# A change to a kernel

A Trainium2 kernel in Tile. Each change is traced through the code before it is run; then its result is given, and at the end why.

## The kernel

This version passes the check below.

~~~python
from contextlib import ExitStack
import concourse.bass as bass
import concourse.tile as tile
from concourse import mybir
from concourse.masks import make_identity
from concourse._compat import with_exitstack
F32 = mybir.dt.float32
F32R = mybir.dt.float32r
BF16 = mybir.dt.bfloat16
I32 = mybir.dt.int32
U16 = mybir.dt.uint16
AF = mybir.ActivationFunctionType
ALU = mybir.AluOpType
AX = mybir.AxisListType
P = 128
HEADS = 8
HD = 32
GROUP = 4
N_KINDS = 4
EPS = 1e-5
SLOPE = 0.2
NEG_INF = -9000000000000000.0
MASKED = -1e30
FLOOR = 1e28
@with_exitstack
def gnn_kernel(
    ctx: ExitStack,
    tc: tile.TileContext,
    x: bass.AP,
    adj: bass.AP,
    wq: bass.AP,
    bq: bass.AP,
    wk: bass.AP,
    bk: bass.AP,
    wv: bass.AP,
    bv: bass.AP,
    wo: bass.AP,
    bo: bass.AP,
    a_0: bass.AP,
    a_1: bass.AP,
    a_2: bass.AP,
    a_3: bass.AP,
    out: bass.AP,
):
    nc = tc.nc
    B, N, D = x.shape
    NT = N // P
    NC = D // P
    SCALE = HD ** (-0.5)
    HALF = 512
    PAIR = 2
    W = PAIR * P
    LAG = NT + 1
    const = ctx.enter_context(tc.tile_pool(name="const", bufs=1))
    graph = ctx.enter_context(tc.tile_pool(name="graph", bufs=2))
    keys = ctx.enter_context(tc.tile_pool(name="keys", bufs=1))
    work = ctx.enter_context(tc.tile_pool(name="work", bufs=2))
    ptp = ctx.enter_context(tc.tile_pool(name="ptp", bufs=4))
    dram = ctx.enter_context(tc.tile_pool(name="dram", bufs=2, space=bass.MemoryType.DRAM))
    small = ctx.enter_context(tc.tile_pool(name="small", bufs=4))
    ps_s = ctx.enter_context(tc.tile_pool(name="ps_s", bufs=1, space=bass.MemoryType.PSUM))
    ps_e = ctx.enter_context(tc.tile_pool(name="ps_e", bufs=2, space=bass.MemoryType.PSUM))
    ps_tr = ctx.enter_context(tc.tile_pool(name="ps_tr", bufs=2, space=bass.MemoryType.PSUM))
    ps_acc = ctx.enter_context(tc.tile_pool(name="ps_acc", bufs=2, space=bass.MemoryType.PSUM))
    ident = const.tile([P, P], F32, name="ident")
    make_identity(nc, ident)
    bq_t = const.tile([P, NC], F32, name="bq_t")
    bk_t = const.tile([P, NC], F32, name="bk_t")
    a_t = const.tile([P, NC, N_KINDS], F32, name="a_t")
    with nc.allow_non_contiguous_dma(reason="a few hundred elements, once"):
        nc.sync.dma_start(out=bq_t, in_=bq.rearrange("(c p) -> p c", p=P))
        nc.sync.dma_start(out=bk_t, in_=bk.rearrange("(c p) -> p c", p=P))
        for k, a in enumerate((a_0, a_1, a_2, a_3)):
            nc.sync.dma_start(out=a_t[:, :, k], in_=a.rearrange("(c p) o -> p (c o)", p=P))
    bv_t = const.tile([P, D], F32, name="bv_t")
    bo_t = const.tile([P, D], F32, name="bo_t")
    nc.sync.dma_start(out=bv_t, in_=bv.partition_broadcast(P))
    nc.sync.dma_start(out=bo_t, in_=bo.partition_broadcast(P))
    def transposed_weight(w, name):
        rows = work.tile([P, NC, D], F32, tag="p", name=f"{name}_rows", bufs=3)
        nc.sync.dma_start(out=rows, in_=w.rearrange("(c p) f -> p c f", p=P))
        wt = const.tile([P, NC, D], F32, name=name)
        tr = ps_tr.tile([P, 4, P], F32, tag="tr", name=f"{name}_tr")
        for fc in range(NC):
            for oc in range(NC):
                nc.tensor.transpose(tr[:, fc * NC + oc, :], rows[:, oc, fc * P : (fc + 1) * P], ident)
        nc.vector.tensor_copy(wt.rearrange("p c f -> p (c f)"), tr.rearrange("p c f -> p (c f)"))
        return wt
    wqT = transposed_weight(wq, "wqT")
    wkT = transposed_weight(wk, "wkT")
    wvT = transposed_weight(wv, "wvT")
    woT = transposed_weight(wo, "woT")
    def norm_of(mv, n, tag):
        g = nc.gpsimd
        shape = [P, n]
        ve = small.tile(shape, F32, tag=f"ve{tag}")
        g.tensor_scalar(ve, mv[:, :, 1], EPS, None, ALU.add)
        half = small.tile(shape, F32, tag=f"half{tag}")
        g.tensor_scalar(half, ve, -0.5, None, ALU.mult)
        first = small.tile(shape, I32, tag=f"first{tag}")
        g.tensor_scalar(first, ve.bitcast(I32), -0.5, float(0x5F3759DF), ALU.mult, ALU.add)
        r = small.tile(shape, F32, tag=f"r{tag}")
        g.tensor_copy(r, first.bitcast(F32))
        for _ in range(4):
            sq = small.tile(shape, F32, tag=f"sq{tag}")
            g.tensor_tensor(sq, r, r, ALU.mult)
            g.tensor_tensor(sq, sq, half, ALU.mult)
            g.tensor_scalar(sq, sq, 1.5, None, ALU.add)
            g.tensor_tensor(r, r, sq, ALU.mult)
        shift = small.tile(shape, F32, tag=f"shift{tag}")
        g.tensor_tensor(shift, mv[:, :, 0], r, ALU.mult)
        g.tensor_scalar(shift, shift, -1.0, None, ALU.mult)
        return r, shift
    def stats_of(xt, mv):
        st = small.tile([P, nc.vector.BN_STATS_DIM], F32, tag="bnst")
        nc.vector.bn_stats(out=st, in_=xt)
        nc.vector.bn_aggr(out=mv, in_=st)
    qds, kds, vs, keysets = {}, {}, {}, {}
    class Pair:
        def __init__(self, b, i):
            self.b, self.i = b, i
            self.cols = slice(i * W, (i + 1) * W)
        def load(self):
            self.x = work.tile([P, PAIR, D], F32, tag="xin")
            nc.sync.dma_start(
                out=self.x, in_=x[self.b, self.cols, :].rearrange("(t p) d -> p t d", p=P)
            )
        def stats(self):
            if self.i == 0:
                b = self.b
                qds[b] = dram.tile([NC, GROUP, 2, HD, N], F32, tag="qd", name=f"qd_{b}")
                kds[b] = dram.tile([NC, GROUP, 2, 2, HD, N], F32, tag="kd", name=f"kd_{b}")
                vs[b] = graph.tile([P, NT, D], F32, tag="v", name=f"v_{b}")
            mv = small.tile([P, PAIR, nc.vector.BN_AGGR_DIM], F32, tag="mv0")
            for t in range(PAIR):
                stats_of(self.x[:, t, :], mv[:, t, :])
            self.norm = norm_of(mv, PAIR, "0")
        def normed(self):
            r, shift = self.norm
            self.h = work.tile([P, PAIR, D], F32, tag="h0", bufs=1)
            for t in range(PAIR):
                nc.scalar.activation(
                    self.h[:, t, :], self.x[:, t, :], AF.Relu,
                    bias=shift[:, t : t + 1], scale=r[:, t : t + 1],
                )
        def turn(self):
            tr = ps_acc.tile([P, NC, PAIR, P], F32, tag="acc", name="trn0")
            for c in range(NC):
                for t in range(PAIR):
                    nc.tensor.transpose(tr[:, c, t, :], self.h[:, t, c * P : (c + 1) * P], ident)
            self.hT = work.tile([P, NC, W], F32, tag="hT")
            nc.scalar.copy(self.hT, tr.rearrange("p c t n -> p c (t n)"))
        def project(self, oc, which):
            wT, bias = ((wkT, bk_t), (wqT, bq_t))[which]
            ps = ps_acc.tile([P, W], F32, tag="acc", name="proj")
            for fc in range(NC):
                nc.tensor.matmul(
                    ps,
                    lhsT=wT[:, fc, oc * P : (oc + 1) * P],
                    rhs=self.hT[:, fc, :],
                    start=(fc == 0),
                    stop=(fc == NC - 1),
                )
            hi = work.tile([P, W], F32R, tag="hi")
            lo = work.tile([P, W], F32R, tag="lo")
            nc.scalar.activation(hi, ps, AF.Identity, bias=bias[:, oc : oc + 1])
            nc.vector.scalar_tensor_tensor(
                lo, ps, bias[:, oc : oc + 1], hi.bitcast(F32), ALU.add, ALU.subtract
            )
            for part, src in enumerate((hi, lo)):
                rows = src.bitcast(F32)
                if which == 0:
                    for twice in range(2):
                        nc.sync.dma_start(out=kds[self.b][oc, :, part, twice, :, self.cols], in_=rows)
                else:
                    nc.sync.dma_start(out=qds[self.b][oc, :, part, :, self.cols], in_=rows)
        def values(self):
            ps = ps_acc.tile([P, PAIR, D], F32, tag="acc", name="vproj")
            for t in range(PAIR):
                for fc in range(NC):
                    nc.tensor.matmul(
                        ps[:, t, :],
                        lhsT=self.hT[:, fc, t * P : (t + 1) * P],
                        rhs=wvT[:, fc, :],
                        start=(fc == 0),
                        stop=(fc == NC - 1),
                    )
            nc.vector.tensor_tensor(
                vs[self.b][:, self.i * PAIR : (self.i + 1) * PAIR, :],
                ps,
                bv_t.unsqueeze(1).to_broadcast([P, PAIR, D]),
                ALU.add,
            )
    def load_key(b, h):
        kt = keys.tile([P, N], F32R, tag=f"k{h}", name=f"k{h}_{b}")
        nc.sync.dma_start(
            out=kt.bitcast(F32),
            in_=kds[b][h // GROUP, h % GROUP].rearrange("l w d n -> (l w d) n"),
        )
        keysets.setdefault(b, {})[h] = kt
    h1s, h1Ts = {}, {}
    class Attend:
        def __init__(self, b, t):
            self.b, self.t = b, t
            self.rows = slice(t * P, (t + 1) * P)
            self.probs, self.turned = {}, {}
        def load(self):
            self.qt = work.tile([P, HEADS, P], F32R, tag="qt")
            for twice in range(2):
                nc.sync.dma_start(
                    out=self.qt[twice * 2 * HD : (twice + 1) * 2 * HD].bitcast(F32),
                    in_=qds[self.b].rearrange("c r l d n -> (l d) (c r) n")[:, :, self.rows],
                )
            self.adj = work.tile([P, N], I32, tag="adj")
            nc.sync.dma_start(out=self.adj, in_=adj[self.b, self.rows, :])
            self.xb = work.tile([P, D], F32, tag="xb")
            nc.sync.dma_start(out=self.xb, in_=x[self.b, self.rows, :])
        def mask(self):
            code = work.tile([P, N], BF16, tag="code0", bufs=1)
            nc.gpsimd.tensor_scalar(code, self.adj, 5.0, -1.0, ALU.min, ALU.max)
            nc.gpsimd.tensor_tensor(self.xb, self.xb, bo_t, ALU.add)
            self.neg = work.tile([P, N], BF16, tag="neg")
            nc.vector.tensor_scalar(self.neg, code, 0.0, MASKED, ALU.is_equal, ALU.mult)
            self.sums = small.tile([P, HEADS], F32, tag="sums")
            self.oT = work.tile([P, NC, P], F32, tag="oT")
        def scores(self, h):
            self.ps = ps_s.tile([P, N], F32, tag="s", name="s")
            for nh in range(N // HALF):
                cols = slice(nh * HALF, (nh + 1) * HALF)
                nc.tensor.matmul(
                    self.ps[:, cols],
                    lhsT=self.qt[:, h, :],
                    rhs=keysets[self.b][h][:, cols],
                    start=True,
                    stop=True,
                )
        def softmax_max(self, h):
            p = work.tile([P, N], F32, tag="p", bufs=3)
            self.nmx = small.tile([P, 1], F32, tag="nmx")
            nc.vector.tensor_tensor_reduce(
                out=p, in0=self.ps, in1=self.neg, scale=-SCALE, scalar=FLOOR,
                op0=ALU.add, op1=ALU.min, accum_out=self.nmx,
            )
            self.probs[h] = p
        def softmax_exp(self, h):
            p = self.probs[h]
            nc.scalar.activation(
                p, p, AF.Exp, bias=self.nmx, scale=-1.0, accum_out=self.sums[:, h : h + 1]
            )
        def turn(self, h, half):
            if half == 0:
                self.turned[h] = ptp.tile([P, NT, P], F32, tag="pT", name="pT")
            turn_half(self.probs[h], self.turned[h], half)
        def reciprocals(self, g):
            rec = small.tile([P, GROUP], F32, tag="rec")
            nc.vector.tensor_scalar(rec, self.sums[:, g * GROUP : (g + 1) * GROUP], 1e-30, None, ALU.max)
            nc.vector.reciprocal(rec, rec)
            wide = work.tile([P, GROUP, HD], F32, tag="wide", bufs=1)
            nc.vector.tensor_copy(wide, rec.unsqueeze(2).to_broadcast([P, GROUP, HD]))
            tr = ps_acc.tile([P, P], F32, tag="acc", name="trr")
            nc.tensor.transpose(tr, wide.rearrange("p g d -> p (g d)"), ident)
            self.recT = work.tile([P, P], F32, tag="recT", bufs=1)
            nc.scalar.copy(self.recT, tr)
        def combine(self, g):
            heads = range(g * GROUP, (g + 1) * GROUP)
            self.o = ps_acc.tile([P, P], F32, tag="acc", name="o")
            for j in range(NT):
                for h in heads:
                    r = slice((h % GROUP) * HD, (h % GROUP + 1) * HD)
                    nc.tensor.matmul(
                        self.o[r, :],
                        lhsT=vs[self.b][:, j, h * HD : (h + 1) * HD],
                        rhs=self.turned[h][:, j, :],
                        start=(j == 0),
                        stop=(j == NT - 1),
                    )
        def combined(self, g):
            nc.vector.tensor_tensor(self.oT[:, g, :], self.o, self.recT, ALU.mult)
        def output(self):
            self.y = ps_acc.tile([P, D], F32, tag="acc", name="y")
            for g in range(NC):
                nc.tensor.matmul(
                    self.y, lhsT=self.oT[:, g, :], rhs=woT[:, g, :], start=(g == 0), stop=(g == NC - 1)
                )
        def residual(self):
            if self.t == 0:
                h1s[self.b] = graph.tile([P, NT, D], F32, tag="h1", name=f"h1_{self.b}")
                h1Ts[self.b] = graph.tile([P, NC, N], F32, tag="h1T", name=f"h1T_{self.b}")
            self.x1 = work.tile([P, D], F32, tag="x1")
            nc.vector.tensor_tensor(self.x1, self.y, self.xb, ALU.add)
            mv = small.tile([P, 1, nc.vector.BN_AGGR_DIM], F32, tag="mv1")
            stats_of(self.x1, mv[:, 0, :])
            self.norm = norm_of(mv, 1, "1")
            if self.t == 0:
                x1ds[self.b] = dram.tile([N, D], F32, tag="x1d", name=f"x1d_{self.b}", bufs=3)
            nc.sync.dma_start(out=x1ds[self.b][self.rows, :], in_=self.x1)
        def normed(self):
            r, shift = self.norm
            nc.scalar.activation(
                h1s[self.b][:, self.t, :], self.x1, AF.Relu, bias=shift[:, 0:1], scale=r[:, 0:1]
            )
        def turn_normed(self):
            tr = ps_acc.tile([P, NC, P], F32, tag="acc", name="trn")
            for c in range(NC):
                nc.tensor.transpose(tr[:, c, :], h1s[self.b][:, self.t, c * P : (c + 1) * P], ident)
            nc.scalar.copy(h1Ts[self.b][:, :, self.rows], tr)
    x1ds = {}
    def turn_half(p, pT, half):
        tr = ps_tr.tile([P, 4, P], F32, tag="tr", name="trp")
        for j in range(4):
            jj = half * 4 + j
            nc.tensor.transpose(tr[:, j, :], p[:, jj * P : (jj + 1) * P], ident)
        nc.scalar.copy(pT[:, half * 4 : half * 4 + 4, :], tr)
    class Edges:
        def __init__(self, b, t):
            self.b, self.t = b, t
            self.rows = slice(t * P, (t + 1) * P)
        def load(self):
            self.adj = work.tile([P, N], I32, tag="adj")
            nc.sync.dma_start(out=self.adj, in_=adj[self.b, self.rows, :])
        def prepare(self):
            self.code = work.tile([P, N], BF16, tag="code1")
            nc.gpsimd.tensor_scalar(self.code, self.adj, 5.0, 0.0, ALU.min, ALU.max)
            self.ha = work.tile([P, NC, N_KINDS, P], F32, tag="ha")
            for c in range(NC):
                nc.gpsimd.tensor_tensor(
                    self.ha[:, c],
                    h1Ts[self.b][:, c, self.rows].unsqueeze(1).to_broadcast([P, N_KINDS, P]),
                    a_t[:, c, :].unsqueeze(2).to_broadcast([P, N_KINDS, P]),
                    ALU.mult,
                )
            self.sel = work.tile([P, N], F32, tag="sel")
            nc.gpsimd.memset(self.sel, NEG_INF)
        def kind(self, k):
            self.is_k = work.tile([P, N], U16, tag="is_k")
            nc.vector.tensor_scalar(self.is_k, self.code, float(k + 1), None, ALU.is_equal)
        def score(self, step, c):
            k, nh = divmod(step, 2)
            cols = slice(nh * HALF, (nh + 1) * HALF)
            if c == 0:
                self.e = ps_e.tile([P, HALF], F32, tag="e", name="e")
            nc.tensor.matmul(
                self.e,
                lhsT=self.ha[:, c, k, :],
                rhs=h1Ts[self.b][:, c, cols],
                start=(c == 0),
                stop=(c == NC - 1),
            )
            if c == NC - 1:
                self.done = (self.e, self.is_k, cols)
        def select(self):
            e, is_k, cols = self.done
            nc.vector.copy_predicated(self.sel[:, cols], is_k[:, cols], e)
        def leak(self):
            self.leaked = work.tile([P, N], F32, tag="leaked", bufs=1)
            nc.vector.scalar_tensor_tensor(
                self.leaked, self.sel, SLOPE, self.sel, ALU.mult, ALU.max
            )
        def softmax_max(self):
            top = small.tile([P, 1], F32, tag="top")
            nc.vector.tensor_reduce(top, self.sel, AX.X, ALU.max, negate=True)
            self.nmx = small.tile([P, 1], F32, tag="nmx1")
            nc.vector.scalar_tensor_tensor(self.nmx, top, SLOPE, top, ALU.mult, ALU.min)
        def softmax_exp(self):
            self.total = small.tile([P, 1], F32, tag="total")
            nc.scalar.activation(
                self.sel, self.leaked, AF.Exp, bias=self.nmx, scale=1.0, accum_out=self.total
            )
            self.x1 = work.tile([P, D], F32, tag="x1b")
            nc.sync.dma_start(out=self.x1, in_=x1ds[self.b][self.rows, :])
        def turn(self, half):
            if half == 0:
                self.pT = ptp.tile([P, NT, P], F32, tag="pT1", name="pT1", bufs=1)
            turn_half(self.sel, self.pT, half)
        def gather(self):
            self.o = ps_acc.tile([P, D], F32, tag="acc", name="o1")
            for j in range(NT):
                nc.tensor.matmul(
                    self.o, lhsT=self.pT[:, j, :], rhs=h1s[self.b][:, j, :],
                    start=(j == 0), stop=(j == NT - 1),
                )
        def store(self):
            rec = small.tile([P, 1], F32, tag="rec1")
            nc.vector.reciprocal(rec, self.total)
            ot = work.tile([P, D], F32, tag="ot")
            nc.vector.scalar_tensor_tensor(ot, self.o, rec, self.x1, ALU.mult, ALU.add)
            nc.sync.dma_start(out=out[self.b, self.rows, :], in_=ot)
    def attend_of(s):
        return Attend(*divmod(s, NT)) if 0 <= s < B * NT else None
    def edges_of(s):
        s -= LAG
        return Edges(*divmod(s, NT)) if 0 <= s < B * NT else None
    N_PAIRS = NT // PAIR
    STEPS = HEADS
    with tc.manual_schedule():
        for i in range(N_PAIRS):
            pair = Pair(0, i)
            pair.load()
            pair.stats()
            pair.normed()
            pair.turn()
            for oc in range(NC):
                for which in range(2):
                    pair.project(oc, which)
            pair.values()
        for h in range(HEADS):
            load_key(0, h)
        was, edge_was = None, None
        now, edge = attend_of(0), None
        now.load()
        now.mask()
        for s in range(B * NT + LAG + 1):
            b, t = divmod(s, NT)
            nxt, edge_nxt = attend_of(s + 1), edges_of(s + 1)
            pair = Pair(b + 1, t - 1) if b + 1 < B and 1 <= t <= N_PAIRS else None
            for h in range(STEPS):
                if now:
                    now.scores(h)
                    if t == NT - 1 and b + 1 < B:
                        load_key(b + 1, h)
                if edge and h % 2 == 0:
                    edge.kind(h // 2)
                if h == 0 and edge_was:
                    edge_was.select()
                if h > 0 and edge:
                    edge.select()
                if h == 1 and was:
                    was.combined(1)
                if now:
                    now.softmax_max(h)
                if h == 0 and edge_was:
                    edge_was.leak()
                if h == 1 and edge_was:
                    edge_was.softmax_max()
                turning = (now, h - 1) if h else (was, HEADS - 1)
                if turning[0]:
                    turning[0].turn(turning[1], 0)
                if edge:
                    edge.score(h, 0)
                if h == 0 and was:
                    was.reciprocals(1)
                if h == 1 and was:
                    was.output()
                if h == 3 and edge_was:
                    edge_was.turn(1)
                if h == 4 and now:
                    now.reciprocals(0)
                if h == 5 and was:
                    was.turn_normed()
                if pair and h == 4:
                    pair.turn()
                if pair and h == 6:
                    pair.project(0, 1)
                if pair and h == 7:
                    pair.project(1, 1)
                if turning[0]:
                    turning[0].turn(turning[1], 1)
                if now:
                    now.softmax_exp(h)
                if edge:
                    edge.score(h, 1)
                if h == 1 and edge_was:
                    edge_was.softmax_exp()
                if h == 0 and was:
                    was.combine(1)
                if h == 2 and edge_was:
                    edge_was.turn(0)
                if h == 3 and edge_was:
                    edge_was.gather()
                if h == 4 and now:
                    now.combine(0)
                if h == 4 and was:
                    was.normed()
                if pair and h == 5:
                    pair.project(0, 0)
                if pair and h == 6:
                    pair.project(1, 0)
                if pair and h == 7:
                    pair.values()
                if h == 2 and was:
                    was.residual()
                if h == 4 and edge_was:
                    edge_was.store()
                if h == 5 and now:
                    now.combined(0)
                if pair and h == 0:
                    pair.load()
                if pair and h == 1:
                    pair.stats()
                if pair and h == 3:
                    pair.normed()
                if h == 2:
                    if nxt:
                        nxt.load()
                    if edge_nxt:
                        edge_nxt.load()
                if h == 6 and nxt:
                    nxt.mask()
                if h == 6 and edge_nxt:
                    edge_nxt.prepare()
            was, now = now, nxt
            edge_was, edge = edge, edge_nxt
_INS = [
    "x", "adj",
    "L0_gnn_Wq", "L0_gnn_bq", "L0_gnn_Wk", "L0_gnn_bk", "L0_gnn_Wv", "L0_gnn_bv", "L0_gnn_Wo", "L0_gnn_bo",
    "L1_gnn_a_0", "L1_gnn_a_1", "L1_gnn_a_2", "L1_gnn_a_3",
]
def kernel(**inputs):
    import numpy as np
    import concourse.bacc as bacc
    from concourse.bass_utils import run_bass_kernel_spmd
    nc = bacc.Bacc("TRN2", target_bir_lowering=False, num_devices=1)
    arrays, args = {}, []
    for name in _INS:
        a = np.ascontiguousarray(inputs[name])
        arrays[f"in_{name}"] = a
        args.append(nc.dram_tensor(f"in_{name}", a.shape, mybir.dt.from_np(a.dtype), kind="ExternalInput").ap())
    shape = inputs["x"].shape
    args.append(nc.dram_tensor("out_0", shape, F32, kind="ExternalOutput").ap())
    with tile.TileContext(nc) as tc:
        gnn_kernel(tc, *args)
    r = run_bass_kernel_spmd(nc, [arrays], core_ids=[0])
    return r.results[0]["out_0"]
~~~

## The check

Each version is built for the chip and then run in the instruction-level simulator with its race detector on. The run must end, and the outputs must be finite and agree with the reference within bounds. A version can fail by a data race, a semaphore race, a deadlock, NaN or inf, wrong values, a read of memory that it has not written, or a refusal by the build. The simulator fills memory that was never written with NaN and refuses most reads of bytes that still belong to an earlier tile. Tile gives a tile its slot at its first write; tiles of one tag take their slots in the order in which the code first writes them, while other ready work may be reordered; a deadlock over slots is found when the kernel is built.

## Change 1, to the kernel above

~~~diff
--- before.py
+++ after.py
@@ -48,9 +48,8 @@
     NC = D // P
     SCALE = HD ** (-0.5)
     HALF = 512
-    PAIR = 2
-    W = PAIR * P
     LAG = NT + 1
+    LEAD = NT + 1
     const = ctx.enter_context(tc.tile_pool(name="const", bufs=1))
     graph = ctx.enter_context(tc.tile_pool(name="graph", bufs=2))
     keys = ctx.enter_context(tc.tile_pool(name="keys", bufs=1))
@@ -101,7 +100,7 @@
         g.tensor_scalar(first, ve.bitcast(I32), -0.5, float(0x5F3759DF), ALU.mult, ALU.add)
         r = small.tile(shape, F32, tag=f"r{tag}")
         g.tensor_copy(r, first.bitcast(F32))
-        for _ in range(4):
+        for _ in range(3):
             sq = small.tile(shape, F32, tag=f"sq{tag}")
             g.tensor_tensor(sq, r, r, ALU.mult)
             g.tensor_tensor(sq, sq, half, ALU.mult)
@@ -116,43 +115,52 @@
         nc.vector.bn_stats(out=st, in_=xt)
         nc.vector.bn_aggr(out=mv, in_=st)
     qds, kds, vs, keysets = {}, {}, {}, {}
-    class Pair:
-        def __init__(self, b, i):
-            self.b, self.i = b, i
-            self.cols = slice(i * W, (i + 1) * W)
+    class Piece:
+        def __init__(self, b, first, n=1):
+            self.b, self.first, self.n = b, first, n
+            self.cols = slice(first * P, (first + n) * P)
+            self.tags = ("xin", "h0", "hT", "hi", "lo") if n == 1 else ("sel", "p", "ha", "qt", "adj")
+        def buffer(self, i, shape, dtype=F32, bufs=2):
+            return work.tile(shape, dtype, tag=self.tags[i], name=self.tags[i], bufs=bufs)
         def load(self):
-            self.x = work.tile([P, PAIR, D], F32, tag="xin")
+            self.x = self.buffer(0, [P, self.n, D])
             nc.sync.dma_start(
                 out=self.x, in_=x[self.b, self.cols, :].rearrange("(t p) d -> p t d", p=P)
             )
         def stats(self):
-            if self.i == 0:
-                b = self.b
-                qds[b] = dram.tile([NC, GROUP, 2, HD, N], F32, tag="qd", name=f"qd_{b}")
-                kds[b] = dram.tile([NC, GROUP, 2, 2, HD, N], F32, tag="kd", name=f"kd_{b}")
-                vs[b] = graph.tile([P, NT, D], F32, tag="v", name=f"v_{b}")
-            mv = small.tile([P, PAIR, nc.vector.BN_AGGR_DIM], F32, tag="mv0")
-            for t in range(PAIR):
+            mv = small.tile([P, self.n, nc.vector.BN_AGGR_DIM], F32, tag=f"mv0{self.n}")
+            for t in range(self.n):
                 stats_of(self.x[:, t, :], mv[:, t, :])
-            self.norm = norm_of(mv, PAIR, "0")
+            self.norm = norm_of(mv, self.n, f"0{self.n}")
         def normed(self):
             r, shift = self.norm
-            self.h = work.tile([P, PAIR, D], F32, tag="h0", bufs=1)
-            for t in range(PAIR):
+            self.h = self.buffer(1, [P, self.n, D], bufs=2 if self.n == 1 else 3)
+            for t in range(self.n):
                 nc.scalar.activation(
                     self.h[:, t, :], self.x[:, t, :], AF.Relu,
                     bias=shift[:, t : t + 1], scale=r[:, t : t + 1],
                 )
         def turn(self):
-            tr = ps_acc.tile([P, NC, PAIR, P], F32, tag="acc", name="trn0")
+            self.hT = self.buffer(2, [P, NC, self.n * P])
             for c in range(NC):
-                for t in range(PAIR):
-                    nc.tensor.transpose(tr[:, c, t, :], self.h[:, t, c * P : (c + 1) * P], ident)
-            self.hT = work.tile([P, NC, W], F32, tag="hT")
-            nc.scalar.copy(self.hT, tr.rearrange("p c t n -> p c (t n)"))
-        def project(self, oc, which):
+                if c == 0 or self.n > 1:
+                    tr = ps_acc.tile([P, NC if self.n == 1 else self.n, P], F32, tag="acc", name="trn0")
+                for t in range(self.n):
+                    nc.tensor.transpose(
+                        tr[:, c if self.n == 1 else t, :], self.h[:, t, c * P : (c + 1) * P], ident
+                    )
+                if self.n > 1:
+                    nc.scalar.copy(self.hT[:, c, :], tr.rearrange("p t n -> p (t n)"))
+            if self.n == 1:
+                nc.scalar.copy(self.hT, tr)
+        def project(self, which, oc):
             wT, bias = ((wkT, bk_t), (wqT, bq_t))[which]
-            ps = ps_acc.tile([P, W], F32, tag="acc", name="proj")
+            b, w = self.b, self.n * P
+            if b not in kds:
+                kds[b] = dram.tile([NC, GROUP, 2, 2, HD, N], F32, tag="kd", name=f"kd_{b}")
+            if b not in qds and which == 1:
+                qds[b] = dram.tile([NC, GROUP, 2, HD, N], F32, tag="qd", name=f"qd_{b}")
+            ps = ps_acc.tile([P, w], F32, tag="acc", name="proj")
             for fc in range(NC):
                 nc.tensor.matmul(
                     ps,
@@ -161,8 +169,9 @@
                     start=(fc == 0),
                     stop=(fc == NC - 1),
                 )
-            hi = work.tile([P, W], F32R, tag="hi")
-            lo = work.tile([P, W], F32R, tag="lo")
+            bufs = 4 if self.n == 1 else 2
+            hi = self.buffer(3, [P, w], F32R, bufs)
+            lo = self.buffer(4, [P, w], F32R, bufs)
             nc.scalar.activation(hi, ps, AF.Identity, bias=bias[:, oc : oc + 1])
             nc.vector.scalar_tensor_tensor(
                 lo, ps, bias[:, oc : oc + 1], hi.bitcast(F32), ALU.add, ALU.subtract
@@ -171,26 +180,24 @@
                 rows = src.bitcast(F32)
                 if which == 0:
                     for twice in range(2):
-                        nc.sync.dma_start(out=kds[self.b][oc, :, part, twice, :, self.cols], in_=rows)
+                        nc.sync.dma_start(out=kds[b][oc, :, part, twice, :, self.cols], in_=rows)
                 else:
-                    nc.sync.dma_start(out=qds[self.b][oc, :, part, :, self.cols], in_=rows)
+                    nc.sync.dma_start(out=qds[b][oc, :, part, :, self.cols], in_=rows)
         def values(self):
-            ps = ps_acc.tile([P, PAIR, D], F32, tag="acc", name="vproj")
-            for t in range(PAIR):
+            b = self.b
+            if b not in vs:
+                vs[b] = graph.tile([P, NT, D], F32, tag="v", name=f"v_{b}")
+            for t in range(self.n):
+                ps = ps_acc.tile([P, D], F32, tag="acc", name="vproj")
                 for fc in range(NC):
                     nc.tensor.matmul(
-                        ps[:, t, :],
+                        ps,
                         lhsT=self.hT[:, fc, t * P : (t + 1) * P],
                         rhs=wvT[:, fc, :],
                         start=(fc == 0),
                         stop=(fc == NC - 1),
                     )
-            nc.vector.tensor_tensor(
-                vs[self.b][:, self.i * PAIR : (self.i + 1) * PAIR, :],
-                ps,
-                bv_t.unsqueeze(1).to_broadcast([P, PAIR, D]),
-                ALU.add,
-            )
+                nc.vector.tensor_tensor(vs[b][:, self.first + t, :], ps, bv_t, ALU.add)
     def load_key(b, h):
         kt = keys.tile([P, N], F32R, tag=f"k{h}", name=f"k{h}_{b}")
         nc.sync.dma_start(
@@ -204,13 +211,14 @@
             self.b, self.t = b, t
             self.rows = slice(t * P, (t + 1) * P)
             self.probs, self.turned = {}, {}
-        def load(self):
+        def load_queries(self):
             self.qt = work.tile([P, HEADS, P], F32R, tag="qt")
             for twice in range(2):
                 nc.sync.dma_start(
                     out=self.qt[twice * 2 * HD : (twice + 1) * 2 * HD].bitcast(F32),
                     in_=qds[self.b].rearrange("c r l d n -> (l d) (c r) n")[:, :, self.rows],
                 )
+        def load(self):
             self.adj = work.tile([P, N], I32, tag="adj")
             nc.sync.dma_start(out=self.adj, in_=adj[self.b, self.rows, :])
             self.xb = work.tile([P, D], F32, tag="xb")
@@ -255,8 +263,10 @@
             rec = small.tile([P, GROUP], F32, tag="rec")
             nc.vector.tensor_scalar(rec, self.sums[:, g * GROUP : (g + 1) * GROUP], 1e-30, None, ALU.max)
             nc.vector.reciprocal(rec, rec)
-            wide = work.tile([P, GROUP, HD], F32, tag="wide", bufs=1)
-            nc.vector.tensor_copy(wide, rec.unsqueeze(2).to_broadcast([P, GROUP, HD]))
+            self.wide = work.tile([P, GROUP, HD], F32, tag="wide", bufs=1)
+            nc.vector.tensor_copy(self.wide, rec.unsqueeze(2).to_broadcast([P, GROUP, HD]))
+        def turn_reciprocals(self):
+            wide = self.wide
             tr = ps_acc.tile([P, P], F32, tag="acc", name="trr")
             nc.tensor.transpose(tr, wide.rearrange("p g d -> p (g d)"), ident)
             self.recT = work.tile([P, P], F32, tag="recT", bufs=1)
@@ -372,9 +382,10 @@
             if half == 0:
                 self.pT = ptp.tile([P, NT, P], F32, tag="pT1", name="pT1", bufs=1)
             turn_half(self.sel, self.pT, half)
-        def gather(self):
-            self.o = ps_acc.tile([P, D], F32, tag="acc", name="o1")
-            for j in range(NT):
+        def gather(self, half):
+            if half == 0:
+                self.o = ps_acc.tile([P, D], F32, tag="acc", name="o1")
+            for j in range(half * NT // 2, (half + 1) * NT // 2):
                 nc.tensor.matmul(
                     self.o, lhsT=self.pT[:, j, :], rhs=h1s[self.b][:, j, :],
                     start=(j == 0), stop=(j == NT - 1),
@@ -390,34 +401,42 @@
     def edges_of(s):
         s -= LAG
         return Edges(*divmod(s, NT)) if 0 <= s < B * NT else None
-    N_PAIRS = NT // PAIR
-    STEPS = HEADS
+    def piece_of(s):
+        s += LEAD
+        return Piece(*divmod(s, NT)) if s < B * NT else None
     with tc.manual_schedule():
-        for i in range(N_PAIRS):
-            pair = Pair(0, i)
-            pair.load()
-            pair.stats()
-            pair.normed()
-            pair.turn()
-            for oc in range(NC):
-                for which in range(2):
-                    pair.project(oc, which)
-            pair.values()
+        first = [Piece(0, 0, 4), Piece(0, 4, 4), Piece(1, 0)]
+        for piece in first:
+            piece.load()
+        for piece in first:
+            piece.stats()
+            piece.normed()
+        for piece in first:
+            piece.turn()
+            for which in range(2):
+                for oc in range(NC):
+                    piece.project(which, oc)
+            piece.values()
+        now, edge, piece = attend_of(0), None, piece_of(0)
+        now.load_queries()
         for h in range(HEADS):
             load_key(0, h)
-        was, edge_was = None, None
-        now, edge = attend_of(0), None
         now.load()
         now.mask()
+        piece.load()
+        was, edge_was, piece_was = None, None, None
         for s in range(B * NT + LAG + 1):
             b, t = divmod(s, NT)
-            nxt, edge_nxt = attend_of(s + 1), edges_of(s + 1)
-            pair = Pair(b + 1, t - 1) if b + 1 < B and 1 <= t <= N_PAIRS else None
-            for h in range(STEPS):
+            nxt, edge_nxt, piece_nxt = attend_of(s + 1), edges_of(s + 1), piece_of(s + 1)
+            for h in range(HEADS):
                 if now:
                     now.scores(h)
                     if t == NT - 1 and b + 1 < B:
                         load_key(b + 1, h)
+                if h == 0 and was:
+                    was.reciprocals(1)
+                if h == 4 and now:
+                    now.reciprocals(0)
                 if edge and h % 2 == 0:
                     edge.kind(h // 2)
                 if h == 0 and edge_was:
@@ -426,80 +445,83 @@
                     edge.select()
                 if h == 1 and was:
                     was.combined(1)
+                if h == 5 and now:
+                    now.combined(0)
                 if now:
                     now.softmax_max(h)
-                if h == 0 and edge_was:
-                    edge_was.leak()
-                if h == 1 and edge_was:
-                    edge_was.softmax_max()
-                turning = (now, h - 1) if h else (was, HEADS - 1)
-                if turning[0]:
-                    turning[0].turn(turning[1], 0)
+                turning, th = (now, h - 1) if h else (was, HEADS - 1)
+                if turning:
+                    turning.turn(th, 0)
                 if edge:
                     edge.score(h, 0)
                 if h == 0 and was:
-                    was.reciprocals(1)
+                    was.turn_reciprocals()
                 if h == 1 and was:
                     was.output()
+                if h == 2 and piece_was:
+                    piece_was.project(1, 1)
                 if h == 3 and edge_was:
-                    edge_was.turn(1)
+                    edge_was.turn(0)
                 if h == 4 and now:
-                    now.reciprocals(0)
-                if h == 5 and was:
-                    was.turn_normed()
-                if pair and h == 4:
-                    pair.turn()
-                if pair and h == 6:
-                    pair.project(0, 1)
-                if pair and h == 7:
-                    pair.project(1, 1)
-                if turning[0]:
-                    turning[0].turn(turning[1], 1)
+                    now.turn_reciprocals()
+                if h == 5 and edge_was:
+                    edge_was.gather(0)
+                if h == 6 and edge_was:
+                    edge_was.gather(1)
+                    edge_was.store()
+                if h == 7 and piece:
+                    piece.project(0, 1)
+                if turning:
+                    turning.turn(th, 1)
                 if now:
                     now.softmax_exp(h)
                 if edge:
                     edge.score(h, 1)
-                if h == 1 and edge_was:
-                    edge_was.softmax_exp()
                 if h == 0 and was:
                     was.combine(1)
-                if h == 2 and edge_was:
-                    edge_was.turn(0)
+                if h == 1 and piece_was:
+                    piece_was.project(1, 0)
+                if h == 2 and piece_was:
+                    piece_was.values()
                 if h == 3 and edge_was:
-                    edge_was.gather()
+                    edge_was.turn(1)
                 if h == 4 and now:
                     now.combine(0)
-                if h == 4 and was:
+                if h == 5 and piece:
+                    piece.turn()
+                if h == 6 and piece:
+                    piece.project(0, 0)
+                if h == 7 and was:
+                    was.turn_normed()
+                if h == 0 and edge_was:
+                    edge_was.leak()
+                if h == 1 and was:
+                    was.residual()
+                if h == 2 and edge_was:
+                    edge_was.softmax_max()
+                    edge_was.softmax_exp()
+                if h == 2 and piece:
+                    piece.stats()
+                if h == 4 and piece:
+                    piece.normed()
+                if h == 6 and was:
                     was.normed()
-                if pair and h == 5:
-                    pair.project(0, 0)
-                if pair and h == 6:
-                    pair.project(1, 0)
-                if pair and h == 7:
-                    pair.values()
-                if h == 2 and was:
-                    was.residual()
-                if h == 4 and edge_was:
-                    edge_was.store()
-                if h == 5 and now:
-                    now.combined(0)
-                if pair and h == 0:
-                    pair.load()
-                if pair and h == 1:
-                    pair.stats()
-                if pair and h == 3:
-                    pair.normed()
                 if h == 2:
                     if nxt:
                         nxt.load()
                     if edge_nxt:
                         edge_nxt.load()
+                    if piece_nxt:
+                        piece_nxt.load()
+                if h == 5 and nxt:
+                    nxt.load_queries()
                 if h == 6 and nxt:
                     nxt.mask()
                 if h == 6 and edge_nxt:
                     edge_nxt.prepare()
             was, now = now, nxt
             edge_was, edge = edge, edge_nxt
+            piece_was, piece = piece, piece_nxt
 _INS = [
     "x", "adj",
     "L0_gnn_Wq", "L0_gnn_bq", "L0_gnn_Wk", "L0_gnn_bk", "L0_gnn_Wv", "L0_gnn_bv", "L0_gnn_Wo", "L0_gnn_bo",
~~~

### Trace

1. Hunks in order.
 - Constants: `PAIR`, `W` go; `LEAD = NT + 1` comes.
 - `norm_of`: four Newton rounds become three.
 - `Pair` becomes `Piece(b, first, n)`. With n=1 it uses tags xin, h0, hT, hi, lo; with n=4 it borrows sel, p, ha, qt, adj. The `qds`, `kds`, `vs` tiles are created lazily.
 - `project(which, oc)`: argument order swapped.
 - `Attend.load` split into `load_queries` and `load`; `reciprocals` split from `turn_reciprocals`.
 - `gather(half)`: one PSUM accumulation over two calls.
 - Prologue: two pieces of four tiles, plus `Piece(1, 0)`.
 - Loop: placement of nearly every stage, and `piece`/`piece_was`.

2. Sizes. `turn_half` fills two halves of four, so NT=8 and N=1024. The weight `tr` takes NC*NC=4 blocks, so NC=2 and D=256. LAG=LEAD=9. B is not printed; `Piece(1, 0)` needs B of at least 2.

3. Do three Newton rounds suffice? The magic-constant seed is within about 3.4%. Each round squares the error times 1.5: 1.7e-3, 4.7e-6, then about 3e-11, below fp32 rounding. The fp32 rounding of the integer seed moves it by tens of units in the last place, far inside 3.4%. Accuracy is unharmed.

4. Borrowed tags. For n=4, x is [128,4,256] fp32, 4 KiB, the size of sel. h is 4 KiB under "p" with `bufs=2 if self.n == 1 else 3`, giving 3 as at the other "p" sites. hT [128,2,512] is 4 KiB like ha. hi and lo are 2 KiB in the 4 KiB slots of qt and adj with 2 buffers, the pool's default. No slot grows. xin, h0, hT, hi, lo went from 4+2+4+2+2 KiB to 2+2+2+2+2; the extra small tags (seven, four slots, 32 B) add under 1 KiB. The total falls.

5. PSUM. s takes 2 banks, e 2, tr 2, acc 2: eight. The widest acc tiles, `[P, w]` with w=512 and trn0 `[P, 4, P]`, are 2048 B, one bank. Matmul width 512 is legal, the limit the Trainium skill gives for one matmul output. For n=1 trn0 is made only at c=0 with NC blocks, copied after the loop; for n=4 one per c, copied into `hT[:, c, :]`. Shapes agree.

6. Does the prologue write before it reads? Pieces (0,0,4) and (0,4,4) cover columns 0..1023 of `kds[0]`, `qds[0]` and all eight `vs[0]` tiles. `load_queries` and `load_key(0, h)` follow in code. `qds[b]` is created under `which == 1`, before use on that branch. `Piece(1, 0)` fills row tile 0 of batch 1, and `piece_of(0)` is (1,1): no tile is skipped.

7. Batch switch. Piece (1,7) is `piece_of(6)`. At s=6 it has stats at h2, normed h4, turn h5, keys at h6 and `project(0, 1)` at h7. At s=7 `load_key(1, 0)` comes at h0, after all key writes. Queries: `project(1, 0)` at s=7 h1, `project(1, 1)` h2; `nxt.load_queries()` for s=8 comes at h5. Values land at s=7 h2, with first use by batch 1 at s=8 h4. Had queries stayed in `load` at h2 they would sit after the projection only by line order; at h5 the gap is plain.

8. DRAM tiles and reuse of graph slots if B>2. `kds[2]` is first written at s=7 h6; `kds[0]` is last read in the prologue. `qds[2]` starts at s=8 h1; `qds[0]` was last read at s=6 h5. `vs[2]` starts at s=8 h2; the last use of `vs[0]`, `was.combine(1)`, is at s=8 h0. h1 of batch 2 is first written by `was.normed()` at s=17 h6; the last reader of batch 0 is `edge_was.gather(1)`, earlier in the same h6 body. That is tight, but the code order is reader then writer. h1T of batch 2 starts at s=17 h7, its old reader ended at s=16 h7.

9. acc slots, two only.
 - h0: trr, copied at once; o.
 - h1: `combined(1)` frees o; y; proj(1,0), consumed; residual frees y.
 - h2: proj(1,1), vproj, both consumed in place.
 - h4: trr, o.
 - h5: `combined(0)` frees o early in the body; o1 opens in gather(0); trn0 takes the other slot and is copied.
 - h6: gather(1), then `edge_was.store()` frees o1 before `piece.project(0, 0)`.
 - h7: proj, then trn.

 Never more than two live; every release precedes the next claim, so no slot cycle shows.

10. Does splitting gather break accumulation? Ranges are 0..3 and 4..7, with start at j=0 and stop at j=7. The Trainium skill states that a `first_mm` clears bits over its own 2 KiB bank and quadrants; the matmuls between hit s, tr, e or the other acc bank. The partial sum survives.

11. Edge tail. Last select at h0 precedes `leak` at h0; `softmax_max` and `softmax_exp` at h2 read sel, leaked; turn halves at h3; gather h5 and h6; store h6 after x1b was loaded at h2. The sel slot is rewritten by `prepare` at h6, after the turns. leaked, pT1 with one slot are each consumed before the next pass.

12. Attend tail. `reciprocals(1)` at h0 follows exp of head 7; `reciprocals(0)` at h4 follows exp of head 3. recT with one slot: written h0, read h1, written h4, read h5. residual moved to h1 after `output`; x1 stays until normed at h6, with two slots. turn_normed at s=8 h7 fills the last columns of h1T; the first edge reads them at s=9 h1. `prepare` at s=8 h6 reads only row block 0.

13. Piece buffers. xin: loaded at s-1 h2, freed s h4, two slots suffice. hT: made h5, last read at s+1 h2, next made s+1 h5. hi and lo have four slots against eight uses spread across stages; their DMAs stand earlier on the sync queue. norm tags "01", "04", "1" do not collide. The swapped argument order is matched at each call: which=0 is keys.

14. Weighing: no stage reads ahead of its writer, no slot claim precedes its release in code. The riskiest new access is the h1 slot reuse at s=17 h6, closed by `edge_was.gather(1)` standing before `was.normed()`. The residual doubt is the unseen B. The forecast is a pass.

Verdict before the run: it passes the check (chance of passing: 88 in 100).

### Result

The version passed the check. It also gave the right result on a Trainium2 chip.

## Why change 1 passed

A near version deadlocked:

~~~text
DeadlockException: Deadlock detected!
Tile h1_2_7713 (needed by I-7939, InstActivation from kernel.py::309) is waiting for a slot of tag 'h1' of pool 'graph' (bufs=2); all of that tag's slots are held by h1_0_854, h1_1_3966.
If the tiles on a line above must be live at the same time, raise bufs= for their tag or give some of them another tag.
  line 543, in kernel: with tile.TileContext(nc) as tc:
~~~

From that version to this one:

~~~diff
--- before.py
+++ after.py
@@ -469,6 +469,7 @@
                 if h == 6 and edge_was:
                     edge_was.gather(1)
+                    edge_was.store()
                 if h == 7 and piece:
-                    piece.project(0, 0)
+                    piece.project(0, 1)
                 if turning:
                     turning.turn(th, 1)
@@ -487,10 +488,10 @@
                 if h == 4 and now:
                     now.combine(0)
-                if h == 5 and was:
+                if h == 5 and piece:
+                    piece.turn()
+                if h == 6 and piece:
+                    piece.project(0, 0)
+                if h == 7 and was:
                     was.turn_normed()
-                if h == 6 and piece:
-                    piece.turn()
-                if h == 7 and piece:
-                    piece.project(0, 1)
                 if h == 0 and edge_was:
                     edge_was.leak()
@@ -500,12 +501,10 @@
                     edge_was.softmax_max()
                     edge_was.softmax_exp()
-                if h == 3 and piece:
+                if h == 2 and piece:
                     piece.stats()
-                if h == 4 and was:
+                if h == 4 and piece:
+                    piece.normed()
+                if h == 6 and was:
                     was.normed()
-                if h == 5 and piece:
-                    piece.normed()
-                if h == 6 and edge_was:
-                    edge_was.store()
                 if h == 2:
                     if nxt:
~~~

The place most open to breakage is the `graph` tag `h1`, which has `bufs=2` slots. `was.normed()` makes the first write of `h1s[self.b]`, so it claims a slot for batch 2 when the previous `Attend` is (2,0), at s=17. In that same pass `edge_was` is s-1-LAG = 7, tile (0,7), and its `gather` reads `h1s[0]` at h5 and h6. Batch 1 is still live too.

In this version `if h == 6 and was:` with `was.normed()` stands below `edge_was.gather(1)` in the same h6 body. The last reader of `h1_0` is therefore already in the order when `h1_2` asks for its slot. `was.turn_normed()` stands at h7, after it.

The near version had `if h == 4 and was:` for `normed`, ahead of `gather(0)` at h5 and `gather(1)` at h6. Its message fits: `h1_2_7713`, needed by I-7939, an `InstActivation`, finds the slots held by `h1_0_854` and `h1_1_3966`. The message does not name the reader; by the code, `gather` of tile (0,7) is the only stage that still reads `h1s[0]` at s=17.

The rule comes from the message and the stated slot rule: when all of a tag's slots are held, a first write gets its slot only once a holder is released, and here the release needs an instruction placed later.

The trace in hindsight. Step 8 decided it: it placed the first write of batch 2's h1 at s=17 h6 and the last reader of batch 0 "earlier in the same h6 body". That is the exact order the near version broke.

Step 13 is false in "four slots against eight uses": each piece calls `project` four times, so each of the tags hi and lo gets four tiles against four slots. Its conclusion stands.

Step 2 and the weighing left B open. The message names `h1_2`, so B is at least 3 and step 8's reuse really runs. The pass, with the right result on the chip, settles the doubts over PSUM slots and three Newton rounds for the tested inputs.

To carry over. When a stage that first writes a per-batch tile is moved in a manually ordered pipeline, find the pass where its tag wraps round its slots, and check that the last reader of the oldest tile stands earlier in the code than that write.
